# A change to a kernel

A Trainium2 kernel in raw Bass. Each change is traced through the code before it is run; then its result is given, and at the end why.

## The inputs

The reference program's inputs, by name, type and shape:

~~~text
x: float32 [64, 256, 257, 2]
L0_tok_sqrt_eig: float32 [1, 256, 257]
L0_tok_pct: float32 [257, 256, 256]
L0_attn_K: float32 [512, 512]
L0_attn_temperature: float32 [1]
L0_attn_bias: float32 [1]
L0_ffn_W: float32 [7, 160, 160]
L0_ffn_b: float32 [7, 160]
~~~

## The kernel

This version passes the check below. Parts that the changes do not touch are left out, as marked.

~~~python
from contextlib import ExitStack
import numpy as np
import concourse.bass as bass
from concourse import mybir
F32 = mybir.dt.float32
F32R = mybir.dt.float32r
U32 = mybir.dt.uint32
ACT = mybir.ActivationFunctionType
ALU = mybir.AluOpType
AX_X = mybir.AxisListType.X
P = 128
NB, NLAT, MMAX, NLON = 64, 256, 257, 512
TILES = NLAT // P
CH = NLON // P
# ... lines 15 to 18 left out
ROW = 40
OUT_LO, OUT_W = 128, 32
FAR = 1048576.0
HALF = NLON // 2
MID = 5
WCOLS = 3 * P + 224
TJ = 8
MAGIC = 12582912.0
def wait(eng, sem, value):
# ... lines 28 to 34 stand in the diff
        def sem(name):
            return ctx.enter_context(nc.semaphore(name))
        xg = sb("xg", [P, RING1, GM * 2, P])
        pg = sb("pg", [P, RING1, GM * 2, NLAT])
# ... lines 39 to 45 stand in the diff
        scaled = sem("s1_scaled")
# ... lines 47 to 52 stand in the diff
        @block.sync
        def _(sp):
            def load(g, b):
                sp.dma_start(xg[:, b], xs_in[:, bass.ds(g * GM * 2, GM * 2), :]).then_inc(loaded[b], 16)
                sp.dma_start(pg[:, b], pct_in[:, bass.ds(g * GM * 2, GM * 2), :]).then_inc(loaded[b], 16)
# ... lines 58 to 63 stand in the diff
                    load(g0 + b, b)
            sp.wait_ge(summed, GROUPS - RING1 + 1)
            sp.dma_start(xg[:, 0, 0:2], xs_in[:, GROUPS * GM * 2:, :]).then_inc(loaded[0], 16)
            sp.dma_start(pg[:, 0, 0:2], pct_in[:, GROUPS * GM * 2:, :]).then_inc(loaded[0], 16)
        @block.vector
        def _(dve):
            def scale(g, b):
                wait(dve, summed, g - 1)
                nc.vector.tensor_tensor(
                    cg[:, b % 2], xg[:, b], se_view(g), ALU.mult).then_inc(scaled, 1)
# ... lines 74 to 85 stand in the diff
                    scale(g0 + b, b)
            dve.wait_ge(loaded[0], 32 * (GROUPS // RING1 + 1))
            dve.wait_ge(summed, GROUPS - 1)
            nc.vector.tensor_tensor(
                cg[:, 0, 0:2], xg[:, 0, 0:2],
                se[:, GROUPS * GM * 2:].unsqueeze(2).to_broadcast([P, 2, P]), ALU.mult).then_inc(scaled, 1)
# ... lines 92 to 114 left out
        def _(act):
            def copy_out(g, b):
# ... lines 117 to 121 left out
                for j in range(4):
                    nc.scalar.copy(stage[:, b % 2, 2 * j:2 * j + 2, :],
                                   bank[(b % 2) * 4 + j][:, :, :]).then_inc(copied, 1)
                act.wait_ge(copied, g * 4 + 4)
                for c in range(2):
                    act.dma_start(spec[:, bass.ds(g * GM + c * NLAT, GM), :],
# ... lines 128 to 133 stand in the diff
            act.wait_ge(summed, GROUPS + 1)
            act.wait_ge(stored[0], 32 * (GROUPS // 2))
            nc.scalar.copy(stage[:, 0, 0, :], bank[0][:, 0, :]).then_inc(copied, 1)
            act.wait_ge(copied, GROUPS * 4 + 1)
            act.dma_start(spec[:, NLAT, :], stage[0:NB, 0, 0, :]).then_inc(stored[0], 16)
            act.wait_ge(stored[0], 32 * (GROUPS // 2) + 16)
            act.wait_ge(stored[1], 32 * (GROUPS // 2))
# ... lines 141 to 168 stand in the diff
        h = sb("h", [P, 4, TILES, NLON])
        xn = sb("xn", [P, 2, TILES, NLON])
        xnhi = sb("xnhi", [P, 4, TILES, NLON], F32R)
        xnlo = sb("xnlo", [P, 4, TILES, NLON], F32R)
        xThi = sb("xThi", [P, 2, CH, NLAT], F32R)
# ... lines 174 to 202 left out
        acc3 = sb("acc3", [P, 2, 3])
        pos = sb("pos", [P, 2, 3])
# ... lines 205 to 219 stand in the diff
        pe_dft = sem("pe_dft")
        pe_xT = sem("pe_xT")
# ... lines 222 to 225 left out
        pe_rank = sem("pe_rank")
# ... lines 227 to 230 left out
        act_tanh = sem("act_tanh")
# ... lines 232 to 234 left out
        act_pos = sem("act_pos")
# ... lines 236 to 259 left out
        pool_idx = sem("pool_idx")
        pool_rec = sem("pool_rec")
# ... lines 262 to 268 stand in the diff
            eng.nop(nofuse=True)
        def slots(eng, slot):
            for i in range(FIRST, LOOP[0]):
                slot(i, i % 4, lambda n: 0 <= n < NB)
            with eng.Fori(LOOP[0], LOOP[1] - 3, 4) as i0:
                for u in range(4):
                    slot(i0 + u, (LOOP[0] + u) % 4, lambda n: True)
            for i in range(LOOP[1], LAST + 1):
# ... lines 277 to 287 stand in the diff
            for n in range(4):
                load(n, n)
            def slot(i, k, has):
                if has(i + 6):
                    sp.wait_ge(pe_dft, (i + 2) * 2 + 2)
                    load(i + 6, (k + 2) % 4)
                if has(i - 2):
                    sp.wait_ge(act_out, (i - 2) * 2 + 2)
# ... lines 296 to 307 left out
        def _(pe):
# ... lines 309 to 332 left out
            def inverse_dft(n, k):
                pe.wait_ge(x_loaded[k], n * 4 + (16 - 4 * k))
                for t in range(TILES):
                    wait(pe, dve_h, (n - 1) * 4 + 2 * t + 2)
                    for q in range(2):
                        for c in range(2):
                            last = nc.tensor.matmul(ps_dft[t][:, q * HALF:(q + 1) * HALF],
                                                    xt[:, k, c * 2 + q, t * P:(t + 1) * P],
                                                    dft[:, c * 2 + q, :], start=(c == 0), stop=(c == 1))
                    last.then_inc(pe_dft, 1)
            def attend(n, k):
# ... lines 344 to 347 left out
                for t in range(TILES):
                    wait(pe, dve_h2, (n - 1) * 2 + t + 1)
                    product3(ps_av[t][:, :],
                             [(pThi[:, s, t * P:(t + 1) * P], pTlo[:, s, t * P:(t + 1) * P],
# ... lines 352 to 358 stand in the diff
            def x_T(n, k):
                pe.wait_ge(dve_xn, n * 2 + 2)
                wait(pe, dve_keylo, n * 2)
                wait(pe, act_keyhi, n * 2)
                for t in range(TILES):
                    for d in range(CH):
                        last = nc.tensor.transpose(ps_kx[t][:, d * P:(d + 1) * P],
                                                   xn[:, k % 2, t, d * P:(d + 1) * P], ident[:, :])
                    last.then_inc(pe_xT, 1)
            def logits(i, k):
# ... lines 369 to 375 stand in the diff
                                      xThi[:, k % 2, e, :], xTlo[:, k % 2, e, :]) for e in range(CH)])
                last.then_inc(pe_logit, 1)
# ... lines 378 to 398 stand in the diff
        def _(act):
            def slot(i, k, has):
                if has(i - 1):
                    act.wait_ge(pe_logit, i)
                    wait(act, pool_l, i - 1)
                    nc.scalar.activation(th[:, :, :], ps_l[:, :, :], ACT.Tanh,
                                         bias=bias[:, 0:1]).then_inc(act_tanh, 1)
# ... lines 406 to 408 left out
                    for t in range(TILES):
                        nc.scalar.activation(pr[:, t, :], lg[:, t, :], ACT.Exp, bias=nmx[:, t:t + 1],
                                             accum_out=ssum[:, (k + 1) % 2, t:t + 1]).then_inc(act_exp, 1)
                if has(i):
                    for b in range(2):
                        act.wait_ge(pe_key, i * 2 + b + 1)
# ... lines 415 to 420 stand in the diff
                    nc.scalar.copy(pThi[:, :, :], ps_pT[:, :, :]).then_inc(act_pThi, 1)
                if has(i + 1):
# ... lines 423 to 425 left out
                    nc.scalar.copy(xnhi[:, (k + 1) % 4], xn[:, (k + 1) % 2]).then_inc(act_xnhi, 1)
                if has(i - 2):
# ... lines 428 to 435 left out
                    for t in range(TILES):
                        nc.scalar.activation(o[:, k % 2, t], h2[:, k % 2, t], ACT.Identity,
                                             bias=sh2[:, k % 2, t:t + 1],
                                             scale=sc2[:, k % 2, t:t + 1]).then_inc(act_out, 1)
                if has(i + 2):
                    n = i + 2
                    for t in range(TILES):
# ... lines 443 to 453 stand in the diff
                        act.wait_ge(pe_xT, n * 2 + t + 1)
# ... lines 455 to 462 stand in the diff
            def slot(i, k, has):
                if has(i - 1):
# ... lines 465 to 546 left out
                if has(i + 1):
# ... lines 548 to 550 left out
                    nc.vector.tensor_tensor(xnlo[:, r4], xn[:, r2], xnhi[:, r4].bitcast(F32),
                                            ALU.subtract).then_inc(dve_xnlo, 1)
                    wait(dve, pe_logit, n - 1)
                    for t in range(TILES):
                        dve.wait_ge(act_xThi, n * 2 + t + 1)
                        nc.vector.tensor_tensor(xTlo[:, r2, :, t * P:(t + 1) * P],
                                                ps_kx[t][:, :].rearrange("p (d w) -> p d w", d=CH),
                                                xThi[:, r2, :, t * P:(t + 1) * P].bitcast(F32),
                                                ALU.subtract).then_inc(dve_xTlo, 1)
            nc.vector.memset(ones[:, :], 1.0).then_inc(consts_set, 1)
            nc.vector.memset(mhalf[:, :], -0.5).then_inc(consts_set, 1)
# ... lines 562 to 571 stand in the diff
            def slot(i, k, has):
                if has(i - 1):
                    pool.wait_ge(act_tanh, i)
                    wait(pool, act_exp, (i - 1) * 2)
                    nc.gpsimd.tensor_tensor(lg[:, :, :], th[:, :, :], band[:, :, :], ALU.add).then_inc(pool_l, 1)
                    pool.wait_ge(dve_max, i * 2)
                    settled(pool)
                    nc.gpsimd.tensor_scalar(nmx[:, :], mx[:, :], -1.0, None, ALU.mult).then_inc(pool_nmx, 1)
                if has(i - 2):
# ... lines 581 to 583 left out
                    nc.gpsimd.tensor_scalar(ve[:, 1, :], mv2[:, r2, :, 1], EPS, None, ALU.add).then_inc(pool_ve, 1)
# ... lines 585 to 626 left out
                if has(i - 2):
# ... lines 628 to 635 left out
                    nc.gpsimd.tensor_tensor(acc3[:, r2, 1:2], acc3[:, r2, 0:1], mask3[:, r2, 0:1],
                                            ALU.add).then_inc(pool_mask, 1)
                    pool.wait_ge(pool_mask, n * 4 + 3)
                    nc.gpsimd.tensor_tensor(acc3[:, r2, 2:3], acc3[:, r2, 1:2], mask3[:, r2, 1:2],
                                            ALU.add).then_inc(pool_mask, 1)
                    if not isinstance(n, int) or n + 1 < NB:
                        pool.wait_ge(pool_mask, n * 4 + 4)
                if has(i + 2):
                    n, r4 = i + 2, (k + 2) % 4
                    pool.wait_ge(dve_mv1, n * 2 + 2)
                    settled(pool)
                    nc.gpsimd.tensor_scalar(ve[:, 0, :], mv1[:, r4, :, 1], EPS, None, ALU.add).then_inc(pool_ve, 1)
# ... lines 648 to 678 stand in the diff
        xin = sb("xin", [64, TJ * P], F32R)
# ... lines 680 to 698 stand in the diff
        feat_made = sem("feat_made")
        feat_T = sem("feat_T")
        xin_made = sem("xin_made")
        pe_layer = sem("pe_layer")
        act_relu = sem("act_relu")
# ... lines 704 to 749 stand in the diff
                f4 = feat[:, :, :].rearrange("p j (q w) -> p j q w", q=2)
                for at in (0, 4):
                    nc.vector.tensor_tensor(f4[:, :, :, at:at + 2], n16[:, :, :].rearrange("p j (b q) -> p j q b", q=2),
                                            v.rearrange("p j (b q) -> p j q b", q=2), ALU.subtract).then_inc(feat_made, 1)
                high = oph[:, :].bitcast(F32).unsqueeze(2).to_broadcast([P, TJ, 2])
                for at in (2, 6):
# ... lines 756 to 776 stand in the diff
                nc.vector.tensor_scalar(res[:, 2], res[:, 1], -MAGIC, 0.0, ALU.add, ALU.max).then_inc(dve_res, 1)
# ... lines 778 to 784 stand in the diff
                for q in range(2):
                    nc.vector.scalar_tensor_tensor(out=oc[:, :, q * 16:(q + 1) * 16], in0=hot[:, q * TJ:(q + 1) * TJ],
# ... lines 787 to 871 stand in the diff
                    nc.gpsimd.indirect_dma_start(
                        out=out_rows, out_offset=bass.IndirectOffsetOnAxis(ap=dest[:, j:j + 1], axis=0),
                        in_=oc[:, j, :], in_offset=None, bounds_check=NB * NLAT * (NLON // OUT_W) - 1,
# ... lines 875 to 890 stand in the diff
    dft = np.zeros((P, 4, HALF))
    for q in range(2):
        m = 2 * p + q
        angle = 2 * np.pi * np.mod(m * j, NLON) / NLON
        dft[:, q] = np.where(m == 0, 1.0, 2.0) * np.cos(angle)
        dft[:, 2 + q] = -2.0 * np.sin(angle)
    dft[0, 2] = np.cos(np.pi * j[0])
# ... lines 898 to 900 left out
    band = np.where(inside, 0.0, -10000.0).reshape(TILES, P, NLAT).transpose(1, 0, 2)
    w16 = np.tile(16.0 - np.arange(16), 4)[None, :].repeat(P, 0)
    row = (np.arange(TILES)[None, :] * P + np.arange(P)[:, None]) * 16.0 + OUT_LO // OUT_W
    tri = (np.arange(P)[:, None] < np.arange(P)[None, :])
    sel = np.zeros((64, 2))
    for at in (0, 32):
        sel[at:at + 4, 0] = 1.0
        sel[at + 4:at + 7, 1] = 1.0
    iota = np.arange(16)[None, :].repeat(P, 0)
    f = lambda a: np.ascontiguousarray(a, dtype=np.float32)
    return dict(dft=f(dft), band=f(band), w16=f(w16), row=f(row), tri=f(tri), ident=f(np.eye(P)),
                sel=f(sel), iota=f(iota))
def ffn_layout(W, b):
    T = W.transpose(0, 2, 1)
    W1 = np.zeros((64, 6, P), W.dtype)
# ... lines 916 to 920 left out
    Wm = np.zeros((P, MID, WCOLS), W.dtype)
    for w in range(MID):
        t = T[1 + w]
        Wm[:, w, 0:P] = t[0:P, 0:P]
        for g in range(4):
# ... lines 926 to 936 stand in the diff
    return dict(W1=W1, Wm=Wm, W7=W7, fb=fb)
def kernel(**inputs):
# ... lines 939 to 942 left out
    xs = x.reshape(NB, 2, P, MMAX, 2).transpose(2, 3, 1, 4, 0).reshape(P, MMAX * 2, P)
    pct = np.asarray(inputs["L0_tok_pct"]).reshape(MMAX, 2, P, NLAT).transpose(2, 0, 1, 3).reshape(P, MMAX * 2, NLAT)
    se = np.asarray(inputs["L0_tok_sqrt_eig"])[0].reshape(2, P, MMAX).transpose(1, 2, 0).reshape(P, MMAX * 2)
    K = np.asarray(inputs["L0_attn_K"]).reshape(CH, P, NLON).transpose(1, 0, 2)
    arrays = dict(xs=xs, pct=pct, se=se, K=K,
                  temp=np.asarray(inputs["L0_attn_temperature"]).reshape(1, 1),
# ... lines 949 to 959 left out
~~~

## The check

Each version is built for the chip and then run in the instruction-level simulator with its race detector on. The run must end, and the outputs must be finite and agree with the reference within bounds. A version can fail by a data race, a semaphore race, a deadlock, NaN or inf, wrong values, a read of memory that it has not written, or a refusal by the build. The simulator fills memory that was never written with NaN and refuses most reads of bytes that still belong to an earlier tile. The race detector takes semaphore waits and drains, with what follows from them, as order. Queue order serves between TensorE's matmuls and transposes, except in the row-tile case below; on another engine it does not order a compute instruction's write after an earlier compute instruction's read, whatever the distance. It also counts as data races, when nothing orders them, two engines on one PSUM bank and 32-partition quadrant, reads included; two matmuls from different row tiles of one tiling mode into one bank and quadrant; and two Pool instructions in which different Q7 cores both read or both write the same 16 partitions, the cores being counted from each operand's start partition. A wait on an engine's compute instruction covers its earlier compute instructions. Most reads of SBUF or PSUM bytes last written under another tensor's name are refused, padding included.

## Change 1, to the kernel above

~~~diff
--- before.py
+++ after.py
@@ -28,7 +28,29 @@
     if isinstance(value, int) and value <= 0:
         return
     eng.wait_ge(sem, value)
-def stage1_spectrum(nc, ctx0, xs_in, pct_in, se_in, spec, recs):
+class OnChip:
+    def __init__(self, nc, ctx):
+        def sb(name, shape, dt=F32):
+            return ctx.enter_context(nc.sbuf_tensor(name, shape, dt))
+        self.dft = sb("dft", [P, 4, HALF])
+        self.Khi = sb("Khi", [P, CH, NLON], F32R)
+        self.Klo = sb("Klo", [P, CH, NLON], F32R)
+        self.band = sb("band", [P, TILES, NLAT])
+        self.w16 = sb("w16", [P, 64])
+        self.tri = sb("tri", [P, P])
+        self.ident = sb("ident", [P, P])
+        self.temp = sb("temp", [P, 1])
+        self.bias = sb("bias", [P, 1])
+        self.rows = sb("rows", [P, TILES])
+        self.Whi = sb("Whi", [P, MID, WCOLS], F32R)
+        self.Wlo = sb("Wlo", [P, MID, WCOLS], F32R)
+        self.W1 = sb("W1", [64, 6, P], F32R)
+        self.W7 = sb("W7", [P, 8, 4])
+        self.fb = sb("fb", [P, 13])
+        self.sel = sb("sel", [64, 2])
+        self.iota = sb("iota", [P, 16])
+        self.count_i = sb("count_i", [P, 1], U32)
+def stage1_spectrum(nc, const, xs_in, pct_in, se_in, K_in, W1_in, Wm_in, others, spec, recs):
     with ExitStack() as ctx:
         def sb(name, shape, dt=F32):
             return ctx.enter_context(nc.sbuf_tensor(name, shape, dt))
@@ -39,7 +61,11 @@
         cg = sb("cg", [P, 2, GM * 2, P])
         se = sb("se", [P, MMAX * 2])
         stage = sb("stage", [P, 2, GM, NLAT])
-        rec0 = sb("rec0", [P, 32, ROW])
+        rec0 = sb("rec0", [P, 8, ROW])
+        Kf = sb("Kf", [P, CH, NLON])
+        Wf = sb("Wf", [P, MID, WCOLS])
+        W1f = sb("W1f", [64, 6, P])
+        W1h = sb("W1h", [64, 6, P], F32R)
         bank = [ctx.enter_context(nc.psum_tensor(f"s1b{i}", [P, 2, NLAT], F32)) for i in range(8)]
         se_loaded = sem("se_loaded")
         loaded = [sem(f"s1_loaded{i}") for i in range(RING1)]
@@ -47,6 +73,9 @@
         summed = sem("s1_summed")
         copied = sem("s1_copied")
         stored = [sem(f"s1_stored{i}") for i in range(2)]
+        const_loaded = sem("const_loaded")
+        const_hi = sem("const_hi")
+        const_lo = sem("const_lo")
         rec_filled = sem("rec_filled")
         rec_stored = sem("rec_stored")
         block = ctx.enter_context(nc.Block())
@@ -58,6 +87,9 @@
             sp.dma_start(se[:, :], se_in).then_inc(se_loaded, 16)
             for b in range(RING1):
                 load(b, b)
+                if b == 1:
+                    for dst, src in ((Kf[:, :, :], K_in), (Wf[:, :, :], Wm_in), (W1f[:, :, :], W1_in), *others):
+                        sp.dma_start(dst, src).then_inc(const_loaded, 16)
             with nc.sync.Fori(RING1, GROUPS - RING1 + 1, RING1) as g0:
                 for b in range(RING1):
                     sp.wait_ge(summed, g0 + (b - RING1 + 1))
@@ -74,12 +106,28 @@
             def se_view(g):
                 v = se[:, bass.ds(g * GM * 2, GM * 2)]
                 return v.unsqueeze(2).to_broadcast([P, GM * 2, P])
+            def split_weights():
+                dve.wait_ge(const_loaded, 16 * (3 + len(others)))
+                dve.wait_ge(const_hi, 3)
+                for lo, full, hi in ((const.Klo, Kf, const.Khi), (const.Wlo, Wf, const.Whi), (W1f, W1f, W1h)):
+                    nc.vector.tensor_tensor(lo[:, :, :], full[:, :, :], hi[:, :, :].bitcast(F32),
+                                            ALU.subtract).then_inc(const_lo, 1)
+                dve.wait_ge(const_lo, 3)
+                nc.vector.tensor_scalar(W1f[:, :, :], W1f[:, :, :], const.sel[:, 1:2], None, ALU.mult).then_inc(const_lo, 1)
+                dve.wait_ge(const_lo, 4)
+                nc.vector.scalar_tensor_tensor(
+                    out=const.W1[:, :, :].rearrange("p a b -> p (a b)"),
+                    in0=W1h[:, :, :].bitcast(F32).rearrange("p a b -> p (a b)"), scalar=const.sel[:, 0:1],
+                    in1=W1f[:, :, :].rearrange("p a b -> p (a b)"), op0=ALU.mult, op1=ALU.add).then_inc(const_lo, 1)
             nc.vector.memset(rec0[:, :, 1:ROW], 0.0).then_inc(rec_filled, 1)
             nc.vector.memset(rec0[:, :, 0:1], FAR).then_inc(rec_filled, 1)
             dve.wait_ge(se_loaded, 16)
             for b in range(RING1):
                 dve.wait_ge(loaded[b], 32)
                 scale(b, b)
+                if b == 1:
+                    split_weights()
+            dve.wait_ge(const_lo, 5)
             with nc.vector.Fori(RING1, GROUPS - RING1 + 1, RING1) as g0:
                 for b in range(RING1):
                     dve.wait_ge(loaded[b], g0 * (32 // RING1) + 32)
@@ -128,6 +176,10 @@
                                   stage[c * NB:(c + 1) * NB, b % 2]).then_inc(stored[b % 2], 16)
             for b in range(RING1):
                 copy_out(b, b)
+                if b == 0:
+                    act.wait_ge(const_loaded, 16 * (3 + len(others)))
+                    for hi, full in ((const.Khi, Kf), (const.Whi, Wf), (W1h, W1f)):
+                        nc.scalar.copy(hi[:, :, :], full[:, :, :]).then_inc(const_hi, 1)
             with nc.scalar.Fori(RING1, GROUPS - RING1 + 1, RING1) as g0:
                 for b in range(RING1):
                     copy_out(g0 + b, b)
@@ -141,28 +193,19 @@
         @block.gpsimd
         def _(pool):
             pool.wait_ge(rec_filled, 2)
-            view = recs.rearrange("(p q r) w -> p q r w", p=P, r=32)
-            for q in range(4):
+            view = recs.rearrange("(p q r) w -> p q r w", p=P, r=8)
+            for q in range(NB * NLAT // (P * 8)):
                 pool.dma_start(view[:, q], rec0[:, :, :]).then_inc(rec_stored, 16)
-            pool.wait_ge(rec_stored, 64)
-def stage2_blocks(nc, ctx0, K_in, temp_in, bias_in, dft_in, band_in, weight16_in, row_in, tri_in, ident_in,
-                  spec, recs, out, count_i):
+            pool.wait_ge(rec_stored, 16 * (NB * NLAT // (P * 8)))
+def stage2_blocks(nc, const, spec, recs, out):
     with ExitStack() as ctx:
         def sb(name, shape, dt=F32):
             return ctx.enter_context(nc.sbuf_tensor(name, shape, dt))
         def sem(name):
             return ctx.enter_context(nc.semaphore(name))
-        dft = sb("dft", [P, 4, HALF])
-        Kf = sb("Kf", [P, CH, NLON])
-        Khi = sb("Khi", [P, CH, NLON], F32R)
-        Klo = sb("Klo", [P, CH, NLON], F32R)
-        band = sb("band", [P, TILES, NLAT])
-        w16 = sb("w16", [P, 64])
-        tri = sb("tri", [P, P])
+        dft, Khi, Klo, band, w16 = const.dft, const.Khi, const.Klo, const.band, const.w16
+        tri, ident, temp, bias, rows = const.tri, const.ident, const.temp, const.bias, const.rows
         ones = sb("ones", [P, P])
-        ident = sb("ident", [P, P])
-        temp = sb("temp", [P, 1])
-        bias = sb("bias", [P, 1])
         mhalf = sb("mhalf", [P, TILES])
         xt = sb("xt", [P, 4, 4, NLAT])
         od = sb("od", [P, TILES, HALF])
@@ -205,15 +248,11 @@
         nom = sb("nom", [P, TILES])
         fidx = sb("fidx", [P, TILES])
         idx = sb("idx", [P, 4, TILES], U32)
-        rows = sb("rows", [P, TILES])
         ps_dft = [ctx.enter_context(nc.psum_tensor(f"ps_dft{i}", [P, NLON], F32)) for i in range(2)]
         ps_kx = [ctx.enter_context(nc.psum_tensor(f"ps_kx{i}", [P, NLON], F32)) for i in range(2)]
         ps_av = [ctx.enter_context(nc.psum_tensor(f"ps_av{i}", [P, NLON], F32)) for i in range(2)]
         ps_l = ctx.enter_context(nc.psum_tensor("ps_l", [P, TILES, NLAT], F32))
         ps_pT = ctx.enter_context(nc.psum_tensor("ps_pT", [P, TILES, NLAT], F32))
-        const_loaded = sem("const_loaded")
-        k_hi = sem("k_hi")
-        k_lo = sem("k_lo")
         consts_set = sem("consts_set")
         x_loaded = [sem(f"x_loaded{i}") for i in range(4)]
         out_stored = [sem(f"out_stored{i}") for i in range(2)]
@@ -262,7 +301,6 @@
         rec_sent = [sem(f"rec_sent{i}") for i in range(4)]
         cnt_stored = sem("cnt_stored")
         block = ctx.enter_context(nc.Block())
-        CONSTS = 11
         FIRST, LAST = -2, NB + 2
         LOOP = (7, NB - 5)
         def settled(eng):
@@ -277,11 +315,6 @@
                 slot(i, i % 4, lambda n: 0 <= n < NB)
         @block.sync
         def _(sp):
-            for dst, src in ((dft[:, :, :], dft_in), (Kf[:, :, :], K_in), (band[:, :, :], band_in),
-                             (w16[:, :], weight16_in), (tri[:, :], tri_in), (ident[:, :], ident_in),
-                             (temp[:, :], temp_in.to_broadcast([P, 1])), (bias[:, :], bias_in.to_broadcast([P, 1])),
-                             (rows[:, :], row_in)):
-                sp.dma_start(dst, src).then_inc(const_loaded, 16)
             def load(n, k):
                 sp.dma_start(xt[:, k].rearrange("p (h q) w -> p h (q w)", h=2),
                              spec[n].rearrange("(h p q) w -> p h (q w)", h=2, q=2)).then_inc(x_loaded[k], 16)
@@ -352,7 +385,7 @@
                                xnhi[:, k, s, :], xnlo[:, k, s, :]) for s in range(TILES)]).then_inc(pe_av, 1)
             def rank(n, k):
                 pe.wait_ge(pool_mask, n * 4 + 4)
-                pe.wait_ge(act_tanh, n + 2 if not isinstance(n, int) else min(n + 2, NB))
+                pe.wait_ge(act_tanh, n + 3 if not isinstance(n, int) else min(n + 3, NB))
                 nc.tensor.matmul(ps_l[:, 0, 0:3], tri[:, :], mask3[:, k % 2, :], start=True, stop=False)
                 nc.tensor.matmul(ps_l[:, 0, 0:3], ones[:, :], acc3[:, k % 2, :],
                                  start=False, stop=True).then_inc(pe_rank, 1)
@@ -369,7 +402,7 @@
                 pe.wait_ge(dve_keylo, i * 2 + 2)
                 pe.wait_ge(act_keyhi, i * 2 + 2)
                 wait(pe, act_tanh, i)
-                wait(pe, act_pos, i - 1)
+                wait(pe, act_pos, i - 2)
                 for t in range(TILES):
                     last = product3(ps_l[:, t, :],
                                     [(keyhi[:, e, t * P:(t + 1) * P], keylo[:, e, t * P:(t + 1) * P],
@@ -378,21 +411,18 @@
             def slot(i, k, has):
                 if has(i):
                     keys(i, k)
+                if has(i - 3):
+                    rank(i - 3, (k + 1) % 4)
                 if has(i - 1):
                     probs_T(i - 1)
                 if has(i + 2):
                     inverse_dft(i + 2, (k + 2) % 4)
                 if has(i - 1):
                     attend(i - 1, (k + 3) % 4)
-                if has(i - 2):
-                    rank(i - 2, (k + 2) % 4)
                 if has(i + 1):
                     x_T(i + 1, (k + 1) % 4)
                 if has(i):
                     logits(i, k)
-            pe.wait_ge(const_loaded, 16 * 9)
-            pe.wait_ge(k_hi, 1)
-            pe.wait_ge(k_lo, 1)
             pe.wait_ge(consts_set, 4)
             slots(nc.tensor, slot)
         @block.scalar
@@ -415,6 +445,11 @@
                         wait(act, pe_logit, i)
                         nc.scalar.copy(keyhi[:, 2 * b:2 * b + 2, :].rearrange("p e w -> p (e w)"),
                                        ps_kx[b][:, :]).then_inc(act_keyhi, 1)
+                if has(i - 3):
+                    n = i - 3
+                    act.wait_ge(pe_rank, n + 1)
+                    wait(act, pool_idx, (n - 1) * 3)
+                    nc.scalar.copy(pos[:, (k + 1) % 2, :], ps_l[:, 0, 0:3]).then_inc(act_pos, 1)
                 if has(i - 1):
                     act.wait_ge(pe_pT, i)
                     wait(act, pe_av, (i - 1) * 2)
@@ -443,11 +478,6 @@
                         act.wait_ge(pe_dft, n * 2 + t + 1)
                         wait(act, dve_h, (n - 1) * 4 + 2 * t + 2)
                         nc.scalar.copy(od[:, t, :], ps_dft[t][:, HALF:NLON]).then_inc(act_od, 1)
-                if has(i - 2):
-                    n = i - 2
-                    act.wait_ge(pe_rank, n + 1)
-                    wait(act, pool_idx, (n - 1) * 3)
-                    nc.scalar.copy(pos[:, k % 2, :], ps_l[:, 0, 0:3]).then_inc(act_pos, 1)
                 if has(i + 1):
                     n = i + 1
                     for t in range(TILES):
@@ -455,8 +485,6 @@
                         wait(act, pe_logit, n - 1)
                         nc.scalar.copy(xThi[:, (k + 1) % 2, :, t * P:(t + 1) * P],
                                        ps_kx[t][:, :].rearrange("p (d w) -> p d w", d=CH)).then_inc(act_xThi, 1)
-            act.wait_ge(const_loaded, 16 * 9)
-            nc.scalar.copy(Khi[:, :, :], Kf[:, :, :]).then_inc(k_hi, 1)
             slots(nc.scalar, slot)
         @block.vector
         def _(dve):
@@ -562,10 +590,6 @@
             nc.vector.memset(mask3[:, :, :], 0.0).then_inc(consts_set, 1)
             nc.vector.memset(acc3[:, :, :], 0.0).then_inc(consts_set, 1)
             nc.vector.memset(rec[:, :, :, :], 0.0).then_inc(consts_set, 1)
-            dve.wait_ge(const_loaded, 16 * 9)
-            dve.wait_ge(k_hi, 1)
-            nc.vector.tensor_tensor(Klo[:, :, :], Kf[:, :, :], Khi[:, :, :].bitcast(F32),
-                                    ALU.subtract).then_inc(k_lo, 1)
             slots(nc.vector, slot)
         @block.gpsimd
         def _(pool):
@@ -648,31 +672,19 @@
                     pool.wait_ge(pool_ve, (max(n - 3, 0) if isinstance(n, int) else n - 3) + n + 1)
                     wait(pool, dve_xn, (n - 3) * 2)
                     nc.gpsimd.tensor_tensor(rstd1[:, r4, :], ve[:, 0, :], mhalf[:, :], ALU.pow).then_inc(pool_rstd1, 1)
-            pool.wait_ge(const_loaded, 16 * 9)
             pool.wait_ge(consts_set, 5)
             slots(nc.gpsimd, slot)
             for r in range(4):
                 pool.wait_ge(rec_sent[r], 32 * (NB // 4))
-            nc.gpsimd.tensor_copy(count_i[:, :], pos[:, (NB - 1) % 2, 2:3])
-def stage3_ffn(nc, W1_in, Wm_in, W7_in, bias_in, sel_in, iota_in, ident_in, recs, out, count_i):
+            nc.gpsimd.tensor_copy(const.count_i[:, :], pos[:, (NB - 1) % 2, 2:3])
+def stage3_ffn(nc, const, recs, out):
     with ExitStack() as ctx:
         def sb(name, shape, dt=F32):
             return ctx.enter_context(nc.sbuf_tensor(name, shape, dt))
         def sem(name):
             return ctx.enter_context(nc.semaphore(name))
-        W1f = sb("W1f", [64, 6, P])
-        W1h = sb("W1h", [64, 6, P], F32R)
-        W1l = sb("W1l", [64, 6, P])
-        W1 = sb("W1", [64, 6, P], F32R)
-        Wf = sb("Wf", [P, MID, WCOLS])
-        Whi = sb("Whi", [P, MID, WCOLS], F32R)
-        Wlo = sb("Wlo", [P, MID, WCOLS], F32R)
-        W7 = sb("W7", [P, 5])
-        fb = sb("fb", [P, 13])
-        sel = sb("sel", [64, 2])
-        iota = sb("iota", [P, 16])
-        ident = sb("ident3", [P, P])
-        rt = sb("rt", [P, 1, TJ, ROW])
+        Whi, Wlo, W1, W7, fb, ident = const.Whi, const.Wlo, const.W1, const.W7, const.fb, const.ident
+        rt = sb("rt", [P, 2, TJ, ROW])
         n16 = sb("n16", [P, TJ, 4])
         oph = sb("oph", [P, TJ], F32R)
         feat = sb("feat", [P, TJ, 64])
@@ -680,19 +692,16 @@
         act_f = sb("act_f", [P, 2, 5, 512])
         act_hi = sb("act_hi", [P, 2, 5, 512], F32R)
         act_lo = sb("act_lo", [P, 2, 5, 512], F32R)
+        y4 = sb("y4", [4, 512])
         res = sb("res", [P, 4, 2 * TJ])
         hot = sb("hot", [P, 2 * TJ, 16])
         oc = sb("oc", [P, TJ, OUT_W])
         dest = sb("dest", [P, TJ], U32)
         ps_main = [ctx.enter_context(nc.psum_tensor(f"ps_main{i}", [P, 512], F32)) for i in range(5)]
         ps_x = [ctx.enter_context(nc.psum_tensor(f"ps_x{i}", [P, 512], F32)) for i in range(2)]
-        ps_y = ctx.enter_context(nc.psum_tensor("ps_y", [P, 2 * TJ], F32))
-        w_loaded = sem("w_loaded")
-        w_hi = sem("w_hi")
-        w_lo = sem("w_lo")
-        w1_lo = sem("w1_lo")
-        feat_zero = sem("feat_zero")
-        rec_loaded = sem("rec_loaded")
+        ps_y = ctx.enter_context(nc.psum_tensor("ps_y", [4, 512], F32))
+        start = sem("ffn_start")
+        rec_loaded = [sem(f"rec_loaded{i}") for i in range(2)]
         rec_used = sem("rec_used")
         oc_free = sem("oc_free")
         feat_part = sem("feat_part")
@@ -704,46 +713,44 @@
         dve_relu = sem("dve_relu")
         dve_relo = sem("dve_relo")
         pe_y = sem("pe_y")
+        act_y = sem("act_y")
+        pe_yT = sem("pe_yT")
         dve_res = sem("dve_res")
         dve_hot = sem("dve_hot")
         scattered = sem("scattered")
         block = ctx.enter_context(nc.Block())
         LAYERS = MID + 1
-        order = (0, 1, 2, 3, 4)
-        def steps(eng, body):
-            count = eng.value_load(count_i[0:1, 0:1], min_val=0, max_val=NB * NLAT)
-            with eng.Fori(0, NB * NLAT // (TJ * P)) as s:
-                with eng.If(count > s * (TJ * P)):
-                    body(s)
+        TOK = TJ * P
+        STEPS = NB * NLAT // TOK
+        def steps(eng, ahead, body):
+            count = eng.value_load(const.count_i[0:1, 0:1], min_val=0, max_val=NB * NLAT)
+            with eng.If(count > 0):
+                ahead()
+            with eng.Fori(0, STEPS, 2) as s0:
+                for u in range(2):
+                    s = s0 + u
+                    with eng.If(count > s * TOK):
+                        body(s, u, lambda: eng.If(count > (s + 1) * TOK))
         @block.sync
         def _(sp):
-            for dst, src in ((W1f[:, :, :], W1_in), (Wf[:, :, :], Wm_in), (W7[:, :], W7_in), (fb[:, :], bias_in),
-                             (sel[:, :], sel_in), (iota[:, :], iota_in), (ident[:, :], ident_in)):
-                sp.dma_start(dst, src).then_inc(w_loaded, 16)
-            def body(s):
-                sp.wait_ge(rec_used, s + 1)
-                sp.dma_start(rt[:, 0], recs[bass.ds(s * (TJ * P), TJ * P), :]
-                             .rearrange("(p j) w -> p j w", p=P)).then_inc(rec_loaded, 16)
-            steps(nc.sync, body)
+            def load(s, u):
+                sp.dma_start(rt[:, u], recs[bass.ds(s * TOK, TOK), :]
+                             .rearrange("(p j) w -> p j w", p=P)).then_inc(rec_loaded[u], 16)
+            def load_in_range(s, u):
+                load(nc.s_assert_within(s, 0, STEPS - 1), u)
+            def body(s, u, coming):
+                with coming():
+                    sp.wait_ge(rec_used, s + 1)
+                    sp.nop(nofuse=True)
+                    load_in_range(s + 1, 1 - u)
+            sp.wait_ge(start, 2)
+            steps(nc.sync, lambda: load(0, 0), body)
         @block.vector
         def _(dve):
-            nc.vector.memset(feat[:, :, :], 0.0).then_inc(feat_zero, 1)
-            nc.vector.memset(rt[:, 0], 0.0).then_inc(rec_used, 1)
-            dve.wait_ge(w_loaded, 16 * 7)
-            dve.wait_ge(w_hi, 2)
-            nc.vector.tensor_tensor(Wlo[:, :, :], Wf[:, :, :], Whi[:, :, :].bitcast(F32), ALU.subtract).then_inc(w_lo, 1)
-            nc.vector.tensor_tensor(W1l[:, :, :], W1f[:, :, :], W1h[:, :, :].bitcast(F32), ALU.subtract).then_inc(w1_lo, 1)
-            dve.wait_ge(w1_lo, 1)
-            nc.vector.tensor_scalar(W1l[:, :, :], W1l[:, :, :], sel[:, 1:2], None, ALU.mult).then_inc(w1_lo, 1)
-            dve.wait_ge(w1_lo, 2)
-            nc.vector.scalar_tensor_tensor(
-                out=W1[:, :, :].rearrange("p a b -> p (a b)"), in0=W1h[:, :, :].bitcast(F32).rearrange("p a b -> p (a b)"),
-                scalar=sel[:, 0:1], in1=W1l[:, :, :].rearrange("p a b -> p (a b)"), op0=ALU.mult, op1=ALU.add).then_inc(w_lo, 1)
-            dve.wait_ge(feat_zero, 1)
-            def body(s):
-                r = rt[:, 0]
+            def features(s, u):
+                r = rt[:, u]
                 v = r[:, :, 1:5]
-                dve.wait_ge(rec_loaded, s * 16 + 16)
+                dve.wait_ge(rec_loaded[u], s * 8 + (16 - 8 * u))
                 nc.vector.tensor_scalar(n16[:, :, :], v, 0.0, 16.0, ALU.is_gt, ALU.mult).then_inc(feat_part, 1)
                 nc.vector.tensor_copy(oph[:, :], r[:, :, 5]).then_inc(feat_part, 1)
                 dve.wait_ge(feat_part, s * 2 + 2)
@@ -756,21 +763,25 @@
                     nc.vector.tensor_copy(f4[:, :, :, at], high).then_inc(feat_made, 1)
                 nc.vector.tensor_tensor(f4[:, :, :, 3], r[:, :, 5].unsqueeze(2).to_broadcast([P, TJ, 2]), high,
                                         ALU.subtract).then_inc(feat_made, 1)
-                for L in range(LAYERS):
-                    for i, g in enumerate(order):
-                        done = s * (5 * LAYERS) + (5 * L + i + 1)
-                        dve.wait_ge(pe_layer, done)
-                        if L < LAYERS - 1:
-                            dve.wait_ge(act_relu, s * (5 * MID) + (5 * L + i + 1))
-                        col = (L if g < 4 else 6 + L)
-                        nc.vector.tensor_scalar(act_f[:, L % 2, g], ps_main[g][:, :], fb[:, col:col + 1], 0.0,
-                                                ALU.add, ALU.max).then_inc(dve_relu, 1)
-                        if L < LAYERS - 1:
-                            dve.wait_ge(dve_relu, done)
-                            nc.vector.tensor_tensor(act_lo[:, L % 2, g], act_f[:, L % 2, g],
-                                                    act_hi[:, L % 2, g].bitcast(F32), ALU.subtract).then_inc(dve_relo, 1)
-                dve.wait_ge(pe_y, s + 1)
-                nc.vector.tensor_scalar(res[:, 0], ps_y[:, :], fb[:, 12:13], -1.0, ALU.add, ALU.max).then_inc(dve_res, 1)
+            def relu(s, L):
+                for g in range(5):
+                    done = s * (5 * LAYERS) + (5 * L + g + 1)
+                    dve.wait_ge(pe_layer, done)
+                    if L < LAYERS - 1:
+                        dve.wait_ge(act_relu, s * (5 * MID) + (5 * L + g + 1))
+                    col = (L if g < 4 else 6 + L)
+                    nc.vector.tensor_scalar(act_f[:, L % 2, g], ps_main[g][:, :], fb[:, col:col + 1], 0.0,
+                                            ALU.add, ALU.max).then_inc(dve_relu, 1)
+                    if L < LAYERS - 1:
+                        dve.wait_ge(dve_relu, done)
+                        nc.vector.tensor_tensor(act_lo[:, L % 2, g], act_f[:, L % 2, g],
+                                                act_hi[:, L % 2, g].bitcast(F32), ALU.subtract).then_inc(dve_relo, 1)
+            def results(s, u):
+                r = rt[:, u]
+                dve.wait_ge(pe_yT, s + 1)
+                nc.vector.tensor_scalar(res[:, 0].rearrange("p (q a c) -> p q a c", q=2, a=2),
+                                        ps_x[0][:, 0:2 * TJ].rearrange("p (c q a) -> p q a c", q=2, a=2),
+                                        fb[:, 12:13], -1.0, ALU.add, ALU.max).then_inc(dve_res, 1)
                 dve.wait_ge(dve_res, s * 4 + 1)
                 nc.vector.tensor_scalar(res[:, 1], res[:, 0], 16.0, MAGIC, ALU.min, ALU.add).then_inc(dve_res, 1)
                 dve.wait_ge(dve_res, s * 4 + 2)
@@ -778,7 +789,7 @@
                 dve.wait_ge(dve_res, s * 4 + 3)
                 nc.vector.tensor_scalar(res[:, 3], res[:, 2], 15.0, None, ALU.min).then_inc(dve_res, 1)
                 dve.wait_ge(dve_res, s * 4 + 4)
-                nc.vector.tensor_tensor(hot[:, :, :], iota[:, :].unsqueeze(1).to_broadcast([P, 2 * TJ, 16]),
+                nc.vector.tensor_tensor(hot[:, :, :], const.iota[:, :].unsqueeze(1).to_broadcast([P, 2 * TJ, 16]),
                                         res[:, 3].unsqueeze(2).to_broadcast([P, 2 * TJ, 16]), ALU.is_equal).then_inc(dve_hot, 1)
                 dve.wait_ge(dve_hot, s + 1)
                 dve.wait_ge(oc_free, s + 1)
@@ -787,85 +798,119 @@
                                                    scalar=2.0, in1=r[:, :, 8 + q * 16:24 + q * 16],
                                                    op0=ALU.mult, op1=ALU.add)
                 nc.vector.tensor_copy(dest[:, :], r[:, :, 0]).then_inc(rec_used, 1)
-            steps(nc.vector, body)
+            def first():
+                features(0, 0)
+                relu(0, 0)
+            def body(s, u, coming):
+                relu(s, 1)
+                with coming():
+                    features(s + 1, 1 - u)
+                for L in range(2, LAYERS):
+                    relu(s, L)
+                with coming():
+                    relu(s + 1, 0)
+                results(s, u)
+            nc.vector.memset(feat[:, :, :], 0.0).then_inc(start, 1)
+            nc.vector.memset(rt[:, :, :, :], 0.0).then_inc(rec_used, 1)
+            nc.vector.memset(res[:, :, :], 0.0).then_inc(start, 1)
+            dve.wait_ge(start, 2)
+            steps(nc.vector, first, body)
         @block.scalar
         def _(act):
-            act.wait_ge(w_loaded, 16 * 7)
-            nc.scalar.copy(Whi[:, :, :], Wf[:, :, :]).then_inc(w_hi, 1)
-            nc.scalar.copy(W1h[:, :, :], W1f[:, :, :]).then_inc(w_hi, 1)
-            def body(s):
+            def round_in(s):
                 act.wait_ge(feat_T, s + 1)
                 for a in range(2):
                     nc.scalar.copy(xin[:, a * 512:(a + 1) * 512], ps_x[a][0:64, :]).then_inc(xin_made, 1)
-                for L in range(LAYERS - 1):
-                    for i, g in enumerate(order):
-                        act.wait_ge(pe_layer, s * (5 * LAYERS) + (5 * L + i + 1))
-                        col = (L if g < 4 else 6 + L)
-                        nc.scalar.activation(act_hi[:, L % 2, g], ps_main[g][:, :], ACT.Relu,
-                                             bias=fb[:, col:col + 1]).then_inc(act_relu, 1)
-            steps(nc.scalar, body)
+            def relu(s, L):
+                for g in range(5):
+                    act.wait_ge(pe_layer, s * (5 * LAYERS) + (5 * L + g + 1))
+                    col = (L if g < 4 else 6 + L)
+                    nc.scalar.activation(act_hi[:, L % 2, g], ps_main[g][:, :], ACT.Relu,
+                                         bias=fb[:, col:col + 1]).then_inc(act_relu, 1)
+            def first():
+                round_in(0)
+                relu(0, 0)
+            def body(s, u, coming):
+                for L in range(1, LAYERS - 1):
+                    relu(s, L)
+                with coming():
+                    round_in(s + 1)
+                    relu(s + 1, 0)
+                act.wait_ge(pe_y, s + 1)
+                nc.scalar.copy(y4[:, :], ps_y[:, :]).then_inc(act_y, 1)
+            steps(nc.scalar, first, body)
         @block.tensor
         def _(pe):
-            pe.wait_ge(w_loaded, 16 * 7)
-            pe.wait_ge(w_lo, 2)
-            def body(s):
+            def features_T(s):
                 pe.wait_ge(feat_made, s * 5 + 5)
                 pe.nop(nofuse=True)
                 for j in range(TJ):
                     last = nc.tensor.transpose(ps_x[j // 4][0:64, (j % 4) * P:(j % 4 + 1) * P], feat[:, j, :], ident[:, :])
                 last.then_inc(feat_T, 1)
+            def first_layer(s):
                 pe.wait_ge(xin_made, s * 2 + 2)
                 for g in range(4):
+                    wait(pe, dve_relu, s * (5 * LAYERS) - 4 + g)
                     nc.tensor.matmul(ps_main[g][:, :], W1[:, g // 2, :], xin[:, (g % 2) * 512:(g % 2 + 1) * 512],
                                      start=True, stop=True).then_inc(pe_layer, 1)
+                wait(pe, dve_relu, s * (5 * LAYERS))
                 for g in range(4):
                     last = nc.tensor.matmul(ps_main[4][:, :], W1[:, 2 + g, :], xin[:, (g % 2) * 512:(g % 2 + 1) * 512],
                                             start=(g == 0), stop=(g == 3))
                 last.then_inc(pe_layer, 1)
+            def layer(s, L):
+                src = (L - 1) % 2
+                def ready(g):
+                    pe.wait_ge(dve_relo, s * (5 * MID) + (5 * (L - 1) + g + 1))
+                def product(out_ap, lo, hi, cols, g, start, stop):
+                    w = L - 1
+                    nc.tensor.matmul(out_ap, Whi[lo:hi, w, cols], act_hi[lo:hi, src, g], start=start, stop=False)
+                    nc.tensor.matmul(out_ap, Whi[lo:hi, w, cols], act_lo[lo:hi, src, g], start=False, stop=False)
+                    return nc.tensor.matmul(out_ap, Wlo[lo:hi, w, cols], act_hi[lo:hi, src, g], start=False, stop=stop)
+                def main(g):
+                    ready(g)
+                    product(ps_main[g][:, :], 0, P, slice(0, P), g, True, False)
+                def rest(g):
+                    product(ps_main[g][:, :], 32 * g, 32 * g + 32, slice(P, 2 * P), 4, False, True).then_inc(pe_layer, 1)
+                for g in range(4):
+                    main(g)
+                ready(4)
+                for g in range(4):
+                    rest(g)
+                for g in range(4):
+                    at = 2 * P + 96 - 32 * g
+                    product(ps_main[4][:, :], 0, P, slice(at, at + P), g, g == 0, False)
+                product(ps_main[4][:, :], 0, P, slice(2 * P + 224, 3 * P + 224), 4, False, True).then_inc(pe_layer, 1)
+            def last_layer(s):
+                pe.wait_ge(dve_relu, s * (5 * LAYERS) + 5 * LAYERS)
+                for g in range(5):
+                    last = nc.tensor.matmul(ps_y[:, :], W7[:, g, :], act_f[:, (LAYERS - 1) % 2, g],
+                                            start=(g == 0), stop=(g == 4))
+                last.then_inc(pe_y, 1)
+            def results_T(s):
+                pe.wait_ge(act_y, s + 1)
+                for c in range(4):
+                    last = nc.tensor.matmul(ps_x[0][:, c * 4:c * 4 + 4], y4[:, c * P:(c + 1) * P], ident[0:4, 0:4],
+                                            start=True, stop=True)
+                last.then_inc(pe_yT, 1)
+            def first():
+                features_T(0)
+                first_layer(0)
+            def body(s, u, coming):
                 for L in range(1, LAYERS):
-                    src = (L - 1) % 2
-                    def ready(i):
-                        pe.wait_ge(dve_relo, s * (5 * MID) + (5 * (L - 1) + i + 1))
-                    def product(out_ap, lo, hi, cols, g, start, stop):
-                        w = L - 1
-                        nc.tensor.matmul(out_ap, Whi[lo:hi, w, cols], act_hi[lo:hi, src, g], start=start, stop=False)
-                        nc.tensor.matmul(out_ap, Whi[lo:hi, w, cols], act_lo[lo:hi, src, g], start=False, stop=False)
-                        return nc.tensor.matmul(out_ap, Wlo[lo:hi, w, cols], act_hi[lo:hi, src, g], start=False, stop=stop)
-                    def main(g):
-                        ready(g)
-                        product(ps_main[g][:, :], 0, P, slice(0, P), g, True, False)
-                    def rest(g):
-                        product(ps_main[g][:, :], 32 * g, 32 * g + 32, slice(P, 2 * P), 4, False, True).then_inc(pe_layer, 1)
-                    main(0)
-                    main(1)
-                    main(2)
-                    ready(4)
-                    rest(0)
-                    rest(1)
-                    rest(2)
-                    main(3)
-                    rest(3)
-                    for g in range(4):
-                        at = 2 * P + 96 - 32 * g
-                        product(ps_main[4][:, :], 0, P, slice(at, at + P), g, g == 0, False)
-                    product(ps_main[4][:, :], 0, P, slice(2 * P + 224, 3 * P + 224), 4, False, True).then_inc(pe_layer, 1)
-                pe.wait_ge(dve_relu, s * (5 * LAYERS) + 5 * LAYERS)
-                for q in range(2):
-                    for j in range(TJ):
-                        g = q * 2 + j // 4
-                        c = slice((j % 4) * P, (j % 4 + 1) * P)
-                        a = (LAYERS - 1) % 2
-                        nc.tensor.matmul(ps_y[:, q * TJ + j:q * TJ + j + 1], act_f[:, a, g, c], W7[:, 0:1],
-                                         start=True, stop=False)
-                        last = nc.tensor.matmul(ps_y[:, q * TJ + j:q * TJ + j + 1], act_f[:, a, 4, c], W7[:, 1 + g:2 + g],
-                                                start=False, stop=True)
-                last.then_inc(pe_y, 1)
-            steps(nc.tensor, body)
+                    layer(s, L)
+                    if L == LAYERS - 2:
+                        with coming():
+                            features_T(s + 1)
+                with coming():
+                    first_layer(s + 1)
+                last_layer(s)
+                results_T(s)
+            steps(nc.tensor, first, body)
         @block.gpsimd
         def _(pool):
-            nc.gpsimd.memset(oc[:, :, :], 0.0).then_inc(oc_free, 1)
             out_rows = out.rearrange("n k (g w) -> (n k g) w", w=OUT_W)
-            def body(s):
+            def body(s, u, coming):
                 pool.wait_ge(rec_used, s + 2)
                 pool.nop(nofuse=True)
                 for j in range(TJ):
@@ -875,16 +920,21 @@
                         oob_is_err=False).then_inc(scattered, 16)
                 pool.wait_ge(scattered, s * (16 * TJ) + 16 * TJ)
                 pool.sem_inc(oc_free, 1)
-            steps(nc.gpsimd, body)
+            nc.gpsimd.memset(oc[:, :, :], 0.0).then_inc(oc_free, 1)
+            steps(nc.gpsimd, lambda: pool.nop(), body)
 def build(nc, xs, pct, se, K, temp, bias, W1, Wm, W7, fb, dft, band, w16, row, tri, ident, sel, iota, out):
     ctx = ExitStack()
     with ctx:
         spec = nc.dram_tensor("spec", (NB, 2 * NLAT, NLAT), F32, kind="Internal").ap()
         recs = nc.dram_tensor("recs", (NB * NLAT, ROW), F32, kind="Internal").ap()
-        count_i = ctx.enter_context(nc.sbuf_tensor("count_i", [P, 1], U32))
-        stage1_spectrum(nc, ctx, xs, pct, se, spec, recs)
-        stage2_blocks(nc, ctx, K, temp, bias, dft, band, w16, row, tri, ident, spec, recs, out, count_i)
-        stage3_ffn(nc, W1, Wm, W7, fb, sel, iota, ident, recs, out, count_i)
+        const = OnChip(nc, ctx)
+        others = [(const.dft[:, :, :], dft), (const.band[:, :, :], band), (const.w16[:, :], w16), (const.tri[:, :], tri),
+                  (const.ident[:, :], ident), (const.temp[:, :], temp.to_broadcast([P, 1])),
+                  (const.bias[:, :], bias.to_broadcast([P, 1])), (const.rows[:, :], row), (const.W7[:, :, :], W7),
+                  (const.fb[:, :], fb), (const.sel[:, :], sel), (const.iota[:, :], iota)]
+        stage1_spectrum(nc, const, xs, pct, se, K, W1, Wm, others, spec, recs)
+        stage2_blocks(nc, const, spec, recs, out)
+        stage3_ffn(nc, const, recs, out)
 def constants():
     p = np.arange(P)[:, None].astype(np.float64)
     j = np.arange(HALF)[None, :].astype(np.float64)
@@ -926,11 +976,11 @@
             Wm[32 * g:32 * g + 32, w, P:2 * P] = t[P:, 0:P]
             Wm[32 * g:32 * g + 32, w, 2 * P + 224 + 32 * g:2 * P + 256 + 32 * g] = t[P:, P:]
         Wm[:, w, 2 * P + 96:2 * P + 128] = t[0:P, P:]
-    W7 = np.zeros((P, 5), W.dtype)
-    W7[:, 0] = T[6, 0:P, 2]
+    W7 = np.zeros((P, 8, 4), W.dtype)
     fb = np.zeros((P, 13), b.dtype)
     for g in range(4):
-        W7[32 * g:32 * g + 32, 1 + g] = T[6, P:, 2]
+        W7[:, g, g] = T[6, 0:P, 2]
+        W7[32 * g:32 * g + 32, 4, g] = T[6, P:, 2]
         fb[32 * g:32 * g + 32, 6:12] = b[0:6, P:].T
     fb[:, 0:6] = b[0:6, 0:P].T
     fb[:, 12] = b[6, 2]
~~~

### Trace

1. The hunks in order.
- `OnChip`: eighteen persistent SBUF tensors. Stage 1: `rec0` shrinks to 8 rows; `Kf`, `Wf`, `W1f`, `W1h` and semaphores `const_loaded`, `const_hi`, `const_lo` are added.
- Stage 1 SP loads the constants after b == 1. DVE gets `split_weights`, ACT the rounding copies, Pool 16 record stores.
- Stage 2: constant loads and splits vanish. `rank` moves from i - 2 to i - 3, right after `keys`; its `act_tanh` wait, the `act_pos` wait of `logits` and the place of the `pos` copy change.
- Stage 3: `rt` gets two slots with `rec_loaded[u]`; `y4`, `act_y`, `pe_yT` and `start` appear; `ps_y` is [4, 512]; the steps are pipelined under `coming()`; `W7` is [P, 8, 4].

2. Does stage 1 fit? `OnChip` bytes per partition: dft 4096, Khi+Klo 16384, band 2048, w16 256, tri+ident 1024, temp+bias+rows 16, Whi+Wlo 2·5·608·4 = 24320, W1 3072, W7 128, fb 52, sel 8, iota 64, count 4: 51472. Four copies of two rows each give GM = 8; 257 = 8·32 + 1 gives GROUPS = 32. RING1 is left out; 4 is the larger plausible value. Then xg 32768, pg 65536, cg 16384, se 2056, stage 16384, rec0 1280, Kf 8192, Wf 12160, W1f+W1h 6144: 160904. The sum is 212376 against about 208 KiB (about 212,800), the usable size the Trainium skill gives for SBUF. About 400 bytes remain, and rounding each tensor to 32 bytes costs 168. It fits for RING1 = 4.

3. Space in stages 2 and 3. Stage 2 loses Kf (8192) and gains about 27.6 KB of FFN weights. Its tensors are partly left out, so no total can be formed. Stage 3 holds 51472 + three 20480 arrays and small ones, far below the limit.

4. Stage 1 constants. SP makes 3 + 12 = 15 loads, 240 counts. Both waits ask `16 * (3 + len(others))` = 240, the full count, so no partial DMA can satisfy them. ACT waits after `copy_out(0, 0)`, which needs only group 0 scaled. DVE waits `const_hi` 3 after scaling group 1. SP has issued loads 0, 1 and the constants by then, so there is no cycle. `W1f` is overwritten in place: ACT's read of it precedes `const_hi` 3. The three subtractions precede `const_lo` 3, the masking precedes 4, and W1's write is count 5, waited before the loop. `sel` has been loaded under its own name.

5. Record fill: 16384 rows = 128·16·8, so q runs 0..15 and the wait is 256. Each piece is [P, 8, 40] on both sides. Closed.

6. Does `rank` overwrite live logits? At slot i, n = i - 3, and `ps_l` holds the logits of i - 1. Their tanh is increment i, and the wait is n + 3 = i. At slot 3: `act_tanh` 3. At slot 65: min(65, 64) = 64. `logits(i)` overwrites after `pos` of i - 3, which is increment i - 2, the value waited. The last slot is NB + 2 = 66, so n = 63 is served. Parity: (i - 3) % 4 = (k + 1) % 4, for both `mask3` and `pos`.

7. At slots 65 and 66 no `logits` separates `rank(n)` from ACT's read of `pos` n - 1. `rank` waits for `pool_mask` n*4 + 4. Pool's use of `pos` must lie in the left-out part ahead of the mask block: the mask of n is made at slot n + 2 and feeds `pos` n, so the index of n comes at slot n + 3, in front of mask n + 1. Thus mask n follows Pool's wait on `pos` n - 1. The earlier version needed this same chain for `rank(63)`. The exact wait is left out.

8. Does the later `pos` close a cycle? Pool's index at slot i needs `pos(i - 3)`, hence `rank(i - 3)`. That needs `keys(i)` (inputs from slot i - 1), mask i - 3 (Pool slot i - 1), and tanh i (after `pool_l` i - 1). ACT in front of it needs `pool_nmx`, which Pool issues in its first block. `pe_key` and `pe_logit` i are earlier PE work. No edge returns to Pool's index.

9. Is `mask3` rewritten under `rank`? Mask i - 2 reuses the buffer of `rank(i - 4)`, PE slot i - 1. The writer's wait is left out. In steady slots the tanh chain of slot i follows `logits(i - 1)`, later on PE than that rank. At slot 65, `attend(63)` in PE slot 64 also follows `rank(61)`. No printed line opens a gap.

10. Stage 3 record ring. `rec_loaded[u]` wait: s = 0 gives 16, s = 1 gives 8 + 8 = 16, s = 2 gives 32, s = 15 gives 128. Each slot's eighth load reaches 128. Load s + 1 waits `rec_used` s + 1; the memset gives 1 and `results(s - 1)` gives s + 1, so the old slot is finished. For s = 15, `coming` asks count > 16384, never true. `load(0, 0)` waits `start` 2, whose second memset follows that of `rt`.

11. Two uses of `ps_x[0]`. `results_T(s)` writes after `act_y` s + 1; ACT's `round_in(s + 1)` precedes that copy. DVE reads after `pe_yT`. `features_T(s + 2)` writes in body s + 1 after layer 4, which waited `dve_relo` increments issued after `results(s)`. A wait on DVE covers its earlier read, so neither race nor bank conflict remains.

12. `ps_main`. `first_layer(s + 1)` waits `dve_relu` 30(s+1) - 4 + g; layer 5 of s, group g, is increment 30s + 26 + g: equal. ACT does not read layer 5. Group 4 waits 30(s+1). For s = 0 the waits are ≤ 0 and skipped. `last_layer` reads `act_f` slot 1, while `relu(s + 1, 0)` writes slot 0; slot 1 is rewritten after DVE's `pe_yT` wait. The `act_hi` and `act_lo` slot 0 writes follow `pe_layer` of the new first layer, behind layer 5 on PE.

13. Same-engine reuse on DVE. Is `hot` rewritten without order in the last step, when no `features` runs? `relu(s, 1)` waits `dve_relu`, later in the queue than the previous `results` reads of `hot`. `n16`, `oph` and `feat` are rewritten after `pe_layer` waits that follow `feat_made`. `y4` is rewritten after `pe_y`, behind the previous `results_T`.

14. Cycles in a step: PE layer 4, then `features_T(s+1)` (needs DVE features after `relu(s, 1)`), layer 5, `first_layer(s+1)` (needs ACT `round_in`, after ACT layer 4), `last_layer`. DVE's `results` waits come last, and `oc_free` s + 1 stems from Pool's step s - 1. All engines branch on the same count.

15. Values. `ps_y[g]` sums `W7[:, g, g]` and the 32-row block of group 4. Column c*4 + g goes to res q*8 + a*4 + c with g = 2q + a: j = 4a + c, as before. `rest(g)` targets its own bank per row tile. Operands of `results_T` are fp32, K = 4, all one row tile; nothing accumulates, so each `start=True` is harmless.

16. No fault is found. The riskiest new access is the write of `results_T` into `ps_x[0]`, closed by `pe.wait_ge(act_y, s + 1)` and, for the next reuse, by `ready`'s `dve_relo` wait. Remaining doubt is the stage 2 space and the left-out waits around `mask3` and the index. The forecast is a pass.

Verdict before the run: it passes the check (chance of passing: 80 in 100).

### Result

The version passed the check.

## Why change 1 passed

A near version failed with a semaphore race:

~~~text
SemaphoreRace: DVE (I-6268) waits for semaphore $170 rec_loaded >= 16, which can be met by SP (I-6186) (incremented it to 16) and also by SP (I-6215) (incremented it to 32): on hardware the wait may pass after either.
~~~

From that version to this one:

~~~diff
--- before.py
+++ after.py
@@ -702,5 +702,5 @@
         ps_y = ctx.enter_context(nc.psum_tensor("ps_y", [4, 512], F32))
         start = sem("ffn_start")
-        rec_loaded = sem("rec_loaded")
+        rec_loaded = [sem(f"rec_loaded{i}") for i in range(2)]
         rec_used = sem("rec_used")
         oc_free = sem("oc_free")
@@ -736,5 +736,5 @@
             def load(s, u):
                 sp.dma_start(rt[:, u], recs[bass.ds(s * TOK, TOK), :]
-                             .rearrange("(p j) w -> p j w", p=P)).then_inc(rec_loaded, 16)
+                             .rearrange("(p j) w -> p j w", p=P)).then_inc(rec_loaded[u], 16)
             def load_in_range(s, u):
                 load(nc.s_assert_within(s, 0, STEPS - 1), u)
@@ -751,5 +751,5 @@
                 r = rt[:, u]
                 v = r[:, :, 1:5]
-                dve.wait_ge(rec_loaded, s * 16 + 16)
+                dve.wait_ge(rec_loaded[u], s * 8 + (16 - 8 * u))
                 nc.vector.tensor_scalar(n16[:, :, :], v, 0.0, 16.0, ALU.is_gt, ALU.mult).then_inc(feat_part, 1)
                 nc.vector.tensor_copy(oph[:, :], r[:, :, 5]).then_inc(feat_part, 1)
~~~

The easiest place to break is the record prefetch in stage 3. SP issues `load(0, 0)`. In body 0 it waits only for `rec_used` 1, which the memset of `rt` already gives, so `load(1, 1)` can be in flight before DVE has passed its first wait in `features(0, 0)`.

With one `rec_loaded`, that wait for 16 can be met by either load. The near version's message says exactly this: DVE (I-6268) waits for 16, and SP (I-6186) takes it to 16 while SP (I-6215) takes it to 32. The two are likely `load(0, 0)` and `load(1, 1)`. The Trainium skill's DMA page gives the same rule for the chip: one semaphore per in-flight slot, because a later DMA's early engine completions can fill the count.

This version uses `.then_inc(rec_loaded[u], 16)` and `dve.wait_ge(rec_loaded[u], s * 8 + (16 - 8 * u))`, which asks 16, 16, 32, ..., 128. The next load on the semaphore of slot 0 is load 2. It waits for `rec_used` 2, which `results(0, 0)` gives after DVE's wait for 16. Load 3 waits for `rec_used` 3 in the same way. Each semaphore therefore has one load outstanding.

The trace in hindsight. The forecast was right. Step 10 decided it: it counts the waits of `rec_loaded[u]` and shows that "the old slot is finished" before the next load of that slot. It never asks whether loads 0 and 1 could meet each other's wait, which is what the split semaphore prevents, and the last step names `ps_x[0]` as the riskiest access instead.

Step 2 guessed RING1 = 4. Steps 3, 7, 8 and 9 rested on left-out lines: the stage 2 tensors, Pool's index block, ACT's wait on `pool_nmx` and the waits around `mask3`. The pass settles those doubts for the check only.

To carry over. When a load is moved ahead so that two DMAs can be in flight and the consumer waits for the first alone, not for the full count of both, check that each slot has its own semaphore and that the next load on it is issued only after the consumer has passed its wait for the previous one, or after the previous one has completed.
